# A change to a kernel

A Trainium2 kernel in raw Bass. Each change is traced through the code before it is run; then its result is given, and at the end why.

## The inputs

From the reference program:

~~~python
kernel_name = 'mk_metaformer_d1_conv_nhwc256_r4_6ef7ac'
~~~

The reference program's inputs, by name, type and shape:

~~~text
x: float32 [4, 48, 48, 64]
L0_conv_W_qkv: float32 [64, 192]
L0_conv_b_qkv: float32 [192]
L0_conv_W_proj: float32 [64, 64]
L0_conv_b_proj: float32 [64]
L0_ffn_router_w: float32 [8, 64]
L0_ffn_w1: float32 [8, 682, 64]
L0_ffn_w2: float32 [8, 64, 682]
L0_ffn_w3: float32 [8, 682, 64]
~~~

## The kernel

This version passes the check below. Parts that the changes do not touch are left out, as marked.

~~~python
from contextlib import ExitStack
import numpy as np
import concourse.bass as bass
from concourse import mybir
F32 = mybir.dt.float32
BF16 = mybir.dt.bfloat16
U32 = mybir.dt.uint32
U16 = mybir.dt.uint16
I32 = mybir.dt.int32
ALU = mybir.AluOpType
ACT = mybir.ActivationFunctionType
AX = mybir.AxisListType.X
P = 128
BATCH, SIDE, C = 4, 48, 64
HEADS, HD = 8, 8
WIN, DIL, SHIFT = 8, 2, 4
N = WIN * WIN
TOKENS = BATCH * SIDE * SIDE
TILES = TOKENS // P
PER_IMAGE = SIDE * SIDE // N
G = 4
GROUPS = TILES // G
QKV = 3 * C
E, H = 8, 682
FULL = H // P
REST = H - FULL * P
CHUNKS = FULL + 1
assert CHUNKS == 6
WCOLS = CHUNKS * P
RING = 3
SLOTS = 384
SUB = SLOTS // P
REGION = TOKENS + SLOTS
MAX_TILES = 2 * TOKENS // SLOTS + E
ROW = C + 2
EPS_C, EPS_T = 1e-6, 1e-5
BIG = -1.0e30
THIRD, THIRD_SHIFT = 171, 9
assert SUB == 3 and all(x * THIRD >> THIRD_SHIFT == x // SUB for x in range(TOKENS // P + SUB + 1))
MASKED_PER_IMAGE = PER_IMAGE // 3
MASK_TILE = BATCH * (PER_IMAGE - MASKED_PER_IMAGE) // 2
LAG_QKV, LAG_ROPE, LAG_TURN, LAG_KBD, LAG_V, LAG_SCORE, LAG_MAX, LAG_PT, LAG_PV, LAG_OT, LAG_PROJ = 1, 2, 2, 3, 3, 4, 5, 6, 7, 8, 8
FILL_GROUPS = 5
DRAIN_GROUPS = 4
LAST_UNMASKED = FILL_GROUPS + E - 1
assert (LAST_UNMASKED + 1) * G == MASK_TILE + LAG_SCORE
FIRST_TILES = 5 * G
K_IDENT, K_COS, K_SIN, K_PAIR, K_HEADMASK, K_VMASK, K_IOTA, K_BASE = 0, 128, 256, 384, 448, 456, 458, 466
K_COLS = 474
B_IDENT, B_TRI, B_ONES, B_MASK = 0, 128, 256, 384
B_COLS = 448
def build(nc, x_win, x_res, w_qkv, w_proj, router, w13, w2, kf, kb, tok_id, pad_rows, out):
    ctx = ExitStack()
    with ctx:
        def sb(name, shape, dt=F32):
            return ctx.enter_context(nc.sbuf_tensor(name, shape, dt))
        def sem(name):
            return ctx.enter_context(nc.semaphore(name))
        rows_dram = nc.dram_tensor("expert_rows", (E * REGION, ROW), U32, kind="Internal").ap()
# ... lines 60 to 68 left out
        tok_sb = sb("tok_sb", [P, TILES])
        pad_sb = sb("pad_sb", [P, SUB, ROW], U32)
        ident = consts[:, K_IDENT:K_IDENT + P]
# ... lines 72 to 136 left out
        til_m = sb("til_m", [P, E])
        ends_f = sb("ends_f", [P, E])
        zero8 = sb("zero8", [P, E])
        minus_half = sb("minus_half", [P, G])
        ends_i = sb("ends_i", [P, E], I32)
        padrow_f = sb("padrow_f", [P, E])
        padrow_i = sb("padrow_i", [P, E], I32)
        w13_sb = sb("w13_sb", [P, E, CHUNKS, P])
        xin = sb("xin", [P, SUB, C + ROW], U32)
        meta = sb("meta", [P, SUB, 2])
        meta_next = sb("meta_next", [P, SUB, 2])
        token = sb("token", [P, SUB], U32)
        xs = sb("xs", [P, SLOTS])
        gate_h = sb("gate_h", [P, RING, SLOTS])
        hid = sb("hid", [P, CHUNKS, SLOTS])
        y_t = sb("y_t", [P, SLOTS])
        y_a = sb("y_a", [P, SUB, C])
        y_out = sb("y_out", [P, SUB, C])
        banks = ctx.enter_context(nc.psum_tensor("bank", [P, 8, 512], F32))
        ps = [banks[:, i, :] for i in range(8)]
        ps_xt = ps[0][0:C, 0:P]
        ps_ot = ps[0][0:C, P:2 * P]
        ps_xn2t = ps[0][:, 2 * P:4 * P]
        ps_log = ps[0][:, 0:G * E]
        ps_qkv = [ps[1], ps[2]]
        ps_pos = ps[1][:, QKV + C + 2 * C:QKV + C + 2 * C + G * E]
        ps_turn = ps[3][:, 0:P + N]
        ps_score = [ps[4], ps[5]]
        ps_pt = ps[6]
        ps_pv = ps[7][:, 0:72]
        ps_proj = ps[7][:, 128:128 + C]
        ps_cnt = ps[7][:, 320:320 + E]
        ps_h = [ps[2 * r][:, 0:SLOTS] for r in range(RING)]
        ps_g = [ps[2 * r + 1][:, 0:SLOTS] for r in range(RING)]
        rest = banks[:, 2 * (FULL % RING):2 * (FULL % RING) + 2, 0:SLOTS // 2]
        ps_x = ps[6][:, 0:SLOTS]
        ps_yt = ps[6][:, 0:SLOTS]
        ps_y = ps[7][:, 0:SLOTS]
        c_in, cb_in = sem("float_consts_in"), sem("other_consts_in")
        x_in, res_in, rest_in = sem("first_x_in"), sem("first_residual_in"), sem("rest_in")
        s_half = sem("minus_half_set")
        s_dummy = sem("dummy_rows_stored")
        w_in, wr_in, we_in = sem("w_qkv_in"), sem("w_proj_and_router_in"), sem("expert_weights_in")
        init_s = sem("init_done")
        wext_s = sem("wext_done")
        s1sum, s1mean, s1c, s1sq, s1var, s1vare, s1rstd, s1xn = [sem("ln1_" + n) for n in ("sum", "mean", "c", "sq", "var", "vare", "rstd", "xn")]
        s_xt, s_xtc = sem("xt_ps"), sem("xt_sb")
        s_qkv, s_ropem, s_qkbd, s_vbd = sem("qkv_ps"), sem("rope_mul"), sem("qk_bd_done"), sem("v_bd_done")
# ... lines 185 to 195 left out
        s_z, s_gden, s_grec, s_gates = sem("z_two"), sem("gate_den"), sem("gate_rec"), sem("gates_done")
        s_chosen, s_members, s_gsum, s_counted, s_tstep = sem("chosen_done"), sem("members_done"), sem("group_sum"), sem("counted_done"), sem("tile_count_step")
        s_pos, s_place, s_place2, s_slotf, s_slotu = sem("pos_ps"), sem("place"), sem("place2"), sem("slot_f"), sem("slot_u")
        s_rows, s_meta = sem("rows_done"), sem("rows_meta")
        s_scat = sem("rows_scattered")
        s_pad = sem("pads_stored")
        s_cnt, s_tile = sem("count_ps"), sem("tile_counts")
        s_xin, s_x2, s_xs = sem("xin_in"), sem("x_ps"), sem("xs_sb")
        s_h, s_silu, s_hid = sem("h_and_g_ps"), sem("silu_done"), sem("hid_done")
        s_yc, s_ytsb, s_yt, s_ya = sem("y_ps"), sem("yt_sb"), sem("yt_ps"), sem("y_even_half")
        s_yout = [sem(f"y_out_{c}") for c in range(SUB)]
        s_added = [sem(f"y_added_{c}") for c in range(SUB)]
        s_held, s_meta_next = sem("meta_of_tail"), sem("meta_of_next")
        out_v = out[0:TOKENS, :].rearrange("(t p) c -> p t c", p=P)
        block = ctx.enter_context(nc.Block())
        def groups(eng, body):
            def ok(t):
                return not isinstance(t, int) or 0 <= t < TILES
            for g in range(FILL_GROUPS):
                body(g * G, ok, False)
            with eng.Fori(FILL_GROUPS * G, (LAST_UNMASKED + 1) * G, G) as b:
                body(b, ok, False)
            with eng.Fori((LAST_UNMASKED + 1) * G, TILES - G, G) as b:
                body(b, ok, True)
            for g in range(GROUPS - 1, GROUPS + DRAIN_GROUPS):
                body(g * G, ok, True)
        def tiles_of(tg):
            if isinstance(tg, int):
                return bass.ds(tg, G)
            return bass.ds(nc.s_assert_within(tg, 0, TILES - G, skip_runtime_bounds_check_because="the loops step through whole groups"), G)
        def after(eng, s, t, back, scale=1):
            v = (t - back + 1) * scale if scale != 1 else t - back + 1
            if not isinstance(v, int):
                eng.wait_ge(s, v)
            elif v > 0:
                eng.wait_ge(s, min(v, TILES * scale))
        def hold(eng):
            eng.nop(nofuse=True)
        @block.sync
        def _(sp):
            sp.dma_start(x_all[:, 0:FIRST_TILES, :], x_win[:, 0:FIRST_TILES, :]).then_inc(x_in, 16)
            sp.dma_start(consts[:], kf).then_inc(c_in, 16)
            sp.dma_start(wqkv_sb[:], w_qkv).then_inc(w_in, 16)
            for dst, src in ((constb[:].bitcast(U16), kb), (tok_sb[:], tok_id), (pad_sb[:], pad_rows)):
                sp.dma_start(dst, src).then_inc(cb_in, 16)
            for dst, src in ((wproj_sb[:], w_proj), (router_sb[:], router)):
                sp.dma_start(dst, src).then_inc(wr_in, 16)
            sp.dma_start(res_all[:, 0:FIRST_TILES, :], x_res[:, 0:FIRST_TILES, :]).then_inc(res_in, 16)
            sp.dma_start(x_all[:, FIRST_TILES:, :], x_win[:, FIRST_TILES:, :]).then_inc(rest_in, 16)
            sp.dma_start(res_all[:, FIRST_TILES:, :], x_res[:, FIRST_TILES:, :]).then_inc(rest_in, 16)
            sp.dma_start(w2_sb[:], w2).then_inc(we_in, 16)
            sp.dma_start(w13_sb[:], w13).then_inc(we_in, 16)
            sp.wait_ge(x_in, 16)
            sp.dma_start(out[TOKENS:TOKENS + SLOTS, :].rearrange("(c p) d -> p c d", p=P), x_all[:, 0:SUB, :]).then_inc(s_dummy, 16)
            def body(b, ok, masked):
                tg = b - 2 * G
                if ok(tg):
                    after(sp, s_t, tg, -(G - 1))
                    sp.dma_start(out_v[:, tiles_of(tg), :], res_all[:, tiles_of(tg), :]).then_inc(s_tout, 16)
            groups(sp, body)
            sp.wait_ge(s_tile, 2)
            for e in range(E):
                at = sp.value_load(padrow_i[0:1, e:e + 1], min_val=e * REGION, max_val=e * REGION + TOKENS)
                sp.dma_start(rows_dram[bass.ds(at, SLOTS), :].rearrange("(c p) r -> p c r", p=P),
                             pad_sb[:]).then_inc(s_pad, 16)
            sp.wait_ge(s_pad, 16 * E)
            sp.wait_ge(s_scat, 16 * 2 * TILES)
            start = 0
            for e in range(E):
                end = sp.value_load(ends_i[0:1, e:e + 1], min_val=e + 1, max_val=MAX_TILES)
                with sp.Fori(start, end) as n:
                    row0 = nc.s_assert_within((n - start) * SLOTS + e * REGION, e * REGION, e * REGION + TOKENS,
                                              skip_runtime_bounds_check_because="an expert's tiles hold at most all tokens")
                    sp.wait_ge(s_x2, n + 1)
                    sp.wait_ge(s_meta_next, n + 1)
                    tile_rows = rows_dram[bass.ds(row0, SLOTS), :].rearrange("(c p) r -> p c r", p=P)
                    sp.dma_start(xin[:, :, 0:C], tile_rows[:, :, 0:C]).then_inc(s_xin, 16)
                    sp.dma_start(xin[:, :, C:C + ROW], tile_rows).then_inc(s_xin, 16)
                start = end
            sp.wait_ge(s_x2, start + 1)
            sp.wait_ge(s_meta_next, start + 1)
            sp.dma_start(xin[:, :, 0:C], pad_sb[:, :, 0:C]).then_inc(s_xin, 16)
            sp.dma_start(xin[:, :, C:C + ROW], pad_sb[:]).then_inc(s_xin, 16)
            sp.wait_ge(s_tout, 16 * GROUPS)
            for c in range(SUB):
                sp.wait_ge(s_added[c], start * 16 + 32)
            hold(sp)
        @block.tensor
        def _(pe):
            pe.wait_ge(c_in, 16)
# ... lines 286 to 288 left out
            def step(b, j, ok, masked):
# ... lines 290 to 310 left out
                if ok(t):
# ... lines 312 to 317 left out
                    hold(pe)
                    pe.transpose(ps_ot, att[:, par, :], ident).then_inc(s_ot, 1)
                t, par = s - LAG_SCORE, (j - LAG_SCORE) % 2
                if ok(t):
# ... lines 322 to 356 left out
                if j == G - 1 and ok(tg):
# ... lines 358 to 362 left out
                    for g in range(1, G):
                        pe.matmul(ps_pos[:, g * E:G * E], ones_b, members[:, 0:G - g, :], start=False, stop=False)
                    pe.matmul(ps_pos, ones_b, counted[:].unsqueeze(1).to_broadcast([P, G, E]), start=False, stop=True).then_inc(s_pos, G)
                t, par = s - LAG_QKV, (j - LAG_QKV) % 2
                if ok(t):
# ... lines 368 to 379 left out
                if ok(t):
# ... lines 381 to 387 left out
                    hold(pe)
                    pe.transpose(ps_xt, xn[:, j, :], ident).then_inc(s_xt, 1)
            def body(b, ok, masked):
                if isinstance(b, int) and b == LAG_PROJ:
                    pe.wait_ge(wr_in, 32)
                    pe.wait_ge(cb_in, 48)
                for j in range(G):
                    step(b, j, ok, masked)
            groups(pe, body)
            pe.wait_ge(s_counted, TILES + G)
            after(pe, s_place, TILES - 1, 0)
            pe.matmul(ps_cnt, ones_b, counted[:], start=True, stop=True).then_inc(s_cnt, 1)
            def turn_rows(n):
                pe.wait_ge(s_xin, (n + 1) * 32)
                if not isinstance(n, int):
                    pe.wait_ge(s_yout[SUB - 1], n + 1)
                hold(pe)
                for c in range(SUB):
                    mm = pe.transpose(ps_x[:, c * P:(c + 1) * P],
                                      xin[:, c, 0:2 * C].bitcast(F32), ident)
                mm.then_inc(s_x2, 1)
            def hidden(n, e, c):
                q = n * CHUNKS + c
                if c == 0:
                    pe.wait_ge(s_xs, n + 1)
                pe.wait_ge(s_hid, q + 1)
                hold(pe)
                if c < FULL:
                    pe.matmul(ps_h[c % RING], w13_sb[0:C, e, c, :], xs[0:C, :], start=True, stop=True)
                    pe.matmul(ps_g[c % RING], w13_sb[C:2 * C, e, c, :], xs[C:2 * C, :], start=True, stop=True).then_inc(s_h, 1)
                else:
                    half = SLOTS // 2
                    pe.matmul(ps_h[c % RING][:, 0:half], w13_sb[0:C, e, c, :], xs[0:C, 0:half], start=True, stop=True)
                    pe.matmul(ps_g[c % RING][:, 0:half], w13_sb[C:2 * C, e, c, :], xs[C:2 * C, half:], start=True, stop=True).then_inc(s_h, 1)
            def down(n, e, pair_no):
                pe.wait_ge(s_hid, n * CHUNKS + (RING + 2 * pair_no + 2))
                hold(pe)
                for half in range(2):
                    c = 2 * pair_no + half
                    mm = pe.matmul(ps_y[half * C:(half + 1) * C, :], w2_sb[:, e, c, :], hid[:, c, :],
                                   start=(c < 2), stop=(c >= CHUNKS - 2))
                mm.then_inc(s_yc, 1)
            def turn_y(k):
                pe.wait_ge(s_ytsb, k + 1)
                hold(pe)
                for c in range(SUB):
                    mm = pe.transpose(ps_yt[:, c * P:(c + 1) * P], y_t[:, c * P:(c + 1) * P], ident)
                mm.then_inc(s_yt, 1)
            pe.wait_ge(we_in, 32)
            turn_rows(0)
            start = 0
            for e in range(E):
                end = pe.value_load(ends_i[0:1, e:e + 1], min_val=e + 1, max_val=MAX_TILES)
                with pe.Fori(start, end) as n:
                    hidden(n, e, 0)
                    hidden(n, e, 1)
                    turn_y(n)
                    hidden(n, e, 2)
                    hidden(n, e, 3)
                    down(n, e, 0)
                    hidden(n, e, 4)
                    hidden(n, e, 5)
                    turn_rows(n + 1)
                    down(n, e, 1)
                    down(n, e, 2)
                start = end
            turn_y(start)
        @block.scalar
        def _(act):
            act.wait_ge(c_in, 16)
            act.wait_ge(init_s, 4)
            def step(b, j, ok, masked):
                s = b + j
                t, par = s - LAG_OT, (j - LAG_OT) % 2
                if ok(t):
                    after(act, s_ot, t, 0)
                    after(act, s_proj, t, 2)
                    act.activation(att_t[0:C, par, :], ps_ot, ACT.Copy).then_inc(s_otc, 1)
                t, par = s - LAG_PT, (j - LAG_PT) % 2
                if ok(t):
                    after(act, s_pt, t, 0)
                    after(act, s_pv, t, 2)
                    act.activation(pt[:, par, :, :], ps_pt[:, :], ACT.Copy).then_inc(s_ptc, 1)
                t, par = s - LAG_V, (j - LAG_V) % 2
                if ok(t):
# ... lines 473 to 483 left out
                if ok(t):
                    after(act, s_turn, t, 0)
                    after(act, s_score, t, 2)
                    after(act, s_kbd, t, 2)
                    act.activation(qkt[:, par, :], ps_turn, ACT.Copy).then_inc(s_qktc, 1)
                tg = b - 3 * G
                if j == 1 and ok(tg):
                    after(act, s_x2t, tg, -(G - 1))
                    act.activation(xn2_t[:].rearrange("p a d -> p (a d)"), ps_xn2t, ACT.Copy).then_inc(s_x2tc, G)
                if j == 2 and ok(tg):
                    after(act, s_log, tg, -(G - 1))
                    after(act, s_idx, tg, 1)
                    act.activation(logits[:].rearrange("p a d -> p (a d)"), ps_log, ACT.Copy).then_inc(s_logc, G)
                t, par = s - LAG_MAX, (j - LAG_MAX) % 2
                if ok(t):
# ... lines 499 to 501 left out
                if ok(t):
                    after(act, s_xt, t, 0)
                    after(act, s_qkv, t, 2)
                    act.activation(xt[0:C, par, :, :].rearrange("p (w r) n -> p w r n", r=2),
                                   ps_xt.rearrange("p (w n) -> p w n", w=2).unsqueeze(2).to_broadcast([C, 2, 2, N]), ACT.Copy).then_inc(s_xtc, 1)
            def body(b, ok, masked):
                for j in range(G):
# ... lines 509 to 517 left out
                    if j == 1 and ok(tg):
                        after(act, s2xn, tg, -(G - 1))
                        after(act, s_rows, tg, 1)
                        act.activation(xkeep[:], xn2[:], ACT.Copy).then_inc(s_keep, G)
                    if j == 3 and ok(tg):
                        after(act, s_topd, tg, -(G - 1))
# ... lines 524 to 528 left out
            def copy_rows(n):
                act.wait_ge(s_x2, n + 2)
                act.activation(xs[:], ps_x, ACT.Copy).then_inc(s_xs, 1)
            copy_rows(0)
            start = 0
            for e in range(E):
                end = act.value_load(ends_i[0:1, e:e + 1], min_val=e + 1, max_val=MAX_TILES)
                with act.Fori(start, end) as n:
                    for c in range(CHUNKS):
                        act.wait_ge(s_h, n * CHUNKS + (c + 1))
                        hold(act)
                        if c < FULL:
                            mm = act.activation(gate_h[:, c % RING, :], ps_h[c % RING], ACT.Silu)
                        else:
                            mm = act.activation(gate_h[0:C, c % RING, :].rearrange("p (a t) -> p a t", a=2), rest[0:C], ACT.Silu)
                        mm.then_inc(s_silu, 1)
                    copy_rows(n + 1)
                    act.wait_ge(s_yc, (n + 1) * (CHUNKS // 2))
                    hold(act)
                    act.activation(y_t[:], ps_y, ACT.Copy).then_inc(s_ytsb, 1)
                start = end
        @block.vector
        def _(dve):
            dve.memset(xt[C:C + 1, :, :, :], 1.0).then_inc(init_s, 1)
            dve.memset(att_t[C:C + 1, :, :], 1.0).then_inc(init_s, 1)
            dve.memset(y_t[:], 0.0).then_inc(s_ytsb, 1)
            dve.memset(hid[C:2 * C, FULL, :], 0.0)
            dve.memset(qk_bd[:], 0.0).then_inc(init_s, 1)
            dve.memset(zero8[:], 0.0).then_inc(s_tile, 1)
            dve.memset(counted[:], 0.0).then_inc(s_counted, G)
            def ln1_total(tg):
                after(dve, s1mean, tg, 1)
                dve.reduce_sum(ln1_sum[:], x_all[:, tiles_of(tg), :], AX).then_inc(s1sum, G)
            def ln1_average(tg):
                after(dve, s1sum, tg, -(G - 1))
                after(dve, s1c, tg, 1)
                dve.tensor_scalar(ln1_mean[:], ln1_sum[:], 1.0 / C, None, ALU.mult).then_inc(s1mean, G)
            def ln1_squares(tg):
                after(dve, s1sq, tg, -(G - 1))
                dve.reduce_sum(ln1_var[:], ln1_sq[:], AX).then_inc(s1var, G)
            def ln1_variance(tg):
                after(dve, s1var, tg, -(G - 1))
                after(dve, s1rstd, tg, 1)
                dve.tensor_scalar(ln1_vare[:], ln1_var[:], 1.0 / C, EPS_C, ALU.mult, ALU.add).then_inc(s1vare, G)
            def ln2_total(tg):
                after(dve, s_t, tg, -(G - 1))
                dve.reduce_sum(ln2_sum[:], res_all[:, tiles_of(tg), :], AX).then_inc(s2sum, G)
            def ln2_average(tg):
                after(dve, s2sum, tg, -(G - 1))
                after(dve, s2c, tg, 1)
                dve.tensor_scalar(ln2_mean[:], ln2_sum[:], 1.0 / C, None, ALU.mult).then_inc(s2mean, G)
            def ln2_squares(tg):
                after(dve, s2sq, tg, -(G - 1))
                dve.reduce_sum(ln2_var[:], ln2_sq[:], AX).then_inc(s2var, G)
            def ln2_variance(tg):
                after(dve, s2var, tg, -(G - 1))
                after(dve, s2rstd, tg, 1)
                dve.tensor_scalar(ln2_vare[:], ln2_var[:], 1.0 / C, EPS_T, ALU.mult, ALU.add).then_inc(s2vare, G)
            def pick(tg):
                after(dve, s_logc, tg, -(G - 1))
                hold(dve)
                for g in range(G):
                    mm = dve.max(top[:, g, :], logits[:, g, :])
                mm.then_inc(s_max8, G)
            def pick_numbers(tg):
                after(dve, s_max8, tg, -(G - 1))
                hold(dve)
                for g in range(G):
                    mm = dve.max_index(top_i[:, g, :], top[:, g, :], logits[:, g, :])
                mm.then_inc(s_idx, G)
                after(dve, s_tope, tg, 1)
                dve.tensor_tensor(top_d[:], top[:], top[:, :, 0:1].to_broadcast([P, G, E]), ALU.subtract).then_inc(s_topd, G)
            def as_float(tg):
                after(dve, s_idx, tg, -(G - 1))
                dve.tensor_copy(top_if[:], top_i[:, :, 0:2]).then_inc(s_idxf, G)
            def mark_chosen(tg):
                after(dve, s_idxf, tg, -(G - 1))
                dve.tensor_tensor(chosen[:], iota8.unsqueeze(1).unsqueeze(1).to_broadcast([P, G, 2, E]),
                                  top_if[:].unsqueeze(3).to_broadcast([P, G, 2, E]), ALU.is_equal).then_inc(s_chosen, G)
            def mark_members(tg):
                after(dve, s_chosen, tg, -(G - 1))
                after(dve, s_pos, tg, 1)
                dve.tensor_tensor(members[:], chosen[:, :, 0, :], chosen[:, :, 1, :], ALU.add).then_inc(s_members, G)
            def sum_members(tg):
                after(dve, s_members, tg, -(G - 1))
                dve.wait_ge(s_counted, tg + G)
                dve.reduce_sum(group_sum[:], members[:].rearrange("p g e -> p e g"), AX).then_inc(s_gsum, G)
            def place_rows(tg):
                after(dve, s_pos, tg, -(G - 1))
                dve.wait_ge(s_counted, tg + G)
                after(dve, s_gsum, tg, -(G - 1))
                dve.tensor_tensor(place[:].rearrange("p g e -> p (g e)"), ps_pos, region_base.unsqueeze(1).to_broadcast([P, G, E]), ALU.add).then_inc(s_place, G)
                dve.tensor_tensor(counted[:], counted[:], group_sum[:], ALU.add).then_inc(s_counted, G)
            def keep_chosen(tg):
                after(dve, s_place, tg, -(G - 1))
                dve.tensor_tensor(place2[:], chosen[:], place[:].unsqueeze(2).to_broadcast([P, G, 2, E]), ALU.mult).then_inc(s_place2, G)
            def slots(tg):
                after(dve, s_place2, tg, -(G - 1))
                after(dve, s_slotu, tg, 1)
                dve.reduce_sum(slot_f[:], place2[:], AX).then_inc(s_slotf, G)
            def gate_sums(tg):
                after(dve, s_tope, tg, -(G - 1))
                dve.reduce_sum(zsum[:], top_e[:], AX)
                dve.reduce_sum(two[:], top_e[:, :, 0:2], AX).then_inc(s_z, G)
            def gate_divisor(tg):
                after(dve, s_z, tg, -(G - 1))
                dve.scalar_tensor_tensor(out=gden[:], in0=zsum[:], scalar=1e-9, in1=two[:], op0=ALU.mult, op1=ALU.add).then_inc(s_gden, G)
            def gate_reciprocal(tg):
                after(dve, s_gden, tg, -(G - 1))
                dve.reciprocal(grec[:], gden[:]).then_inc(s_grec, G)
            def gate_values(tg):
                after(dve, s_grec, tg, -(G - 1))
                after(dve, s_meta, tg, 1)
                dve.tensor_tensor(gates[:], top_e[:, :, 0:2], grec[:].unsqueeze(2).to_broadcast([P, G, 2]), ALU.mult).then_inc(s_gates, G)
            def step(b, j, ok):
# ... lines 644 to 697 left out
                if ok(t):
                    after(dve, s_max, t, 0)
                    after(dve, s_pt, t, 2)
                    dve.tensor_tensor(probs[:, par, :, :], sc, smax[:, par, :].unsqueeze(2).to_broadcast([P, HEADS, N]), ALU.subtract).then_inc(s_sub, 1)
                t, par = s - LAG_PROJ, (j - LAG_PROJ) % 2
                if ok(t):
                    after(dve, s_proj, t, 0)
                    dve.tensor_tensor(res_all[:, t, :], ps_proj, res_all[:, t, :], ALU.add).then_inc(s_t, 1)
                if j == 0 and ok(send):
                    gate_divisor(send)
# ... lines 708 to 712 left out
                if ok(t):
                    after(dve, s_qktc, t, 0)
                    after(dve, s_score, t, 2)
                    dve.tensor_tensor(k_bd[:, par, :, :], qkt[:, par, P:P + N].unsqueeze(1).to_broadcast([P, HEADS, N]),
                                      head_mask.unsqueeze(2).to_broadcast([P, HEADS, N]), ALU.mult).then_inc(s_kbd, 1)
                if j == 0 and ok(send):
                    gate_reciprocal(send)
# ... lines 720 to 744 left out
            dve.tensor_copy(dst[:, :, 0, :], src[:, :, 1, :])
            dve.tensor_copy(dst[:, :, 1, :], src[:, :, 0, :]).then_inc(wext_s, 1)
            ln1_squares(0)
            ln1_variance(0)
            dve.wait_ge(init_s, 4)
            def body(b, ok, masked):
                if isinstance(b, int) and b == FIRST_TILES - 2 * G:
                    dve.wait_ge(rest_in, 32)
                if isinstance(b, int) and b == LAG_PROJ:
                    dve.wait_ge(res_in, 16)
                for j in range(G):
                    step(b, j, ok)
# ... lines 757 to 759 left out
            dve.wait_ge(s_tstep, 1)
            dve.tensor_scalar(til_f[:], cnt_f[:], float(SLOTS - 1), None, ALU.add).then_inc(s_tstep, 1)
            dve.tensor_tensor(padrow_f[:], cnt_f[:], region_base, ALU.add).then_inc(s_tstep, 1)
            dve.wait_ge(s_tstep, 3)
            dve.tensor_copy(til_i[:], til_f[:]).then_inc(s_tstep, 1)
# ... lines 765 to 769 left out
            dve.wait_ge(s_tstep, 7)
            dve.tensor_scalar(til_m[:], til_f[:], float(THIRD), None, ALU.mult).then_inc(s_tstep, 1)
            dve.wait_ge(s_tstep, 8)
            dve.tensor_copy(til_i[:], til_m[:]).then_inc(s_tstep, 1)
# ... lines 774 to 776 left out
            dve.tensor_copy(til_f[:], til_s[:]).then_inc(s_tstep, 1)
            dve.wait_ge(s_tstep, 11)
            dve.tensor_scalar(til_m[:], til_f[:], 1.0, None, ALU.max).then_inc(s_tstep, 1)
            dve.wait_ge(s_tstep, 12)
            dve.tensor_tensor_scan(ends_f[:], til_m[:], zero8[:], 0.0, ALU.add, ALU.add).then_inc(s_tstep, 1)
            dve.wait_ge(s_tstep, 13)
            dve.tensor_copy(ends_i[:], ends_f[:]).then_inc(s_tile, 1)
            dve.engine_nop().then_inc(s_hid, RING)
            dve.engine_nop().then_inc(s_x2, 1)
            dve.engine_nop().then_inc(s_meta_next, 1)
            dve.tensor_copy(meta[:], pad_sb[:, :, C:ROW].bitcast(F32)).then_inc(s_held, 1)
            dve.memset(y_out[:], 0.0)
            for c in range(SUB):
                dve.tensor_copy(token[:, c:c + 1], pad_sb[:, c, ROW - 1:ROW].bitcast(F32)).then_inc(s_yout[c], 1)
            def tail(k):
                dve.wait_ge(s_yt, k + 1)
                dve.wait_ge(s_held, k + 1)
                hold(dve)
                y4 = ps_yt.rearrange("p (c h d) -> p c h d", h=2, d=C)
                gate = meta[:, :, 0:1]
                dve.tensor_tensor(y_a[:], y4[:, :, 0, :], gate.to_broadcast([P, SUB, C]), ALU.mult).then_inc(s_ya, 1)
                dve.wait_ge(s_ya, k + 1)
                for c in range(SUB):
                    dve.wait_ge(s_added[c], (k + 1) * 16)
                    hold(dve)
                    dve.tensor_copy(token[:, c:c + 1], meta[:, c, 1:2])
                    dve.scalar_tensor_tensor(out=y_out[:, c, :], in0=y4[:, c, 1, :], scalar=gate[:, c, :], in1=y_a[:, c, :],
                                             op0=ALU.mult, op1=ALU.add).then_inc(s_yout[c], 1)
            def keep_meta(n):
                dve.wait_ge(s_xin, (n + 1) * 32)
                dve.wait_ge(s_held, n + 1)
                hold(dve)
                dve.tensor_copy(meta_next[:], xin[:, :, 2 * C:C + ROW].bitcast(F32)).then_inc(s_meta_next, 1)
            def shift_meta(n):
                dve.wait_ge(s_meta_next, n + 2)
                dve.wait_ge(s_yout[SUB - 1], n + 2)
                hold(dve)
                dve.tensor_copy(meta[:], meta_next[:]).then_inc(s_held, 1)
            keep_meta(0)
            dve.wait_ge(s_tile, 2)
            start = 0
            for e in range(E):
                end = dve.value_load(ends_i[0:1, e:e + 1], min_val=e + 1, max_val=MAX_TILES)
                with dve.Fori(start, end) as n:
                    for c in range(CHUNKS):
                        dve.wait_ge(s_silu, n * CHUNKS + (c + 1))
                        hold(dve)
                        if c < FULL:
                            mm = dve.tensor_tensor(hid[:, c, :], gate_h[:, c % RING, :], ps_g[c % RING], ALU.mult)
                        else:
                            mm = dve.tensor_tensor(hid[0:C, c, :].rearrange("p (a t) -> p a t", a=2),
                                                   gate_h[0:C, c % RING, :].rearrange("p (a t) -> p a t", a=2), rest[C:2 * C], ALU.mult)
                        mm.then_inc(s_hid, 1)
                        if c == 1:
                            tail(n)
                        if c == 3:
                            shift_meta(n)
                            keep_meta(n + 1)
                start = end
            tail(start)
        @block.gpsimd
        def _(pool):
            pool.memset(minus_half[:], -0.5).then_inc(s_half, 1)
            pool.wait_ge(x_in, 16)
            pool.wait_ge(s_half, 1)
            def center(x, mean, c, sq, s_mean, s_c, s_sq, s_var, s_norm, tg):
                after(pool, s_mean, tg, -(G - 1))
                after(pool, s_norm, tg, 1)
                pool.tensor_tensor(c[:], x, mean[:].unsqueeze(2).to_broadcast([P, G, C]), ALU.subtract).then_inc(s_c, G)
                after(pool, s_c, tg, -(G - 1))
                after(pool, s_var, tg, 1)
                pool.tensor_tensor(sq[:], c[:], c[:], ALU.mult).then_inc(s_sq, G)
            def scale1(tg, half):
                a = half * 2
                if half == 0:
                    after(pool, s1vare, tg, -(G - 1))
                    pool.tensor_tensor(ln1_rstd[:], ln1_vare[:], minus_half[:], ALU.pow).then_inc(s1rstd, G)
                after(pool, s1rstd, tg, -(G - 1))
                after(pool, s_xt, tg - G + a + 1, 0)
                pool.tensor_tensor(xn[:, a:a + 2, :], ln1_c[:, a:a + 2, :], ln1_rstd[:, a:a + 2].unsqueeze(2).to_broadcast([P, 2, C]), ALU.mult).then_inc(s1xn, 2)
            def scatter(tg, picks):
                for i in picks:
                    pool.indirect_dma_start(rows_dram, bass.IndirectOffsetOnAxis(ap=slot_u[:, i // 2, i % 2:i % 2 + 1], axis=0),
                                            rows[:, i // 2, i % 2, :], None).then_inc(s_scat, 16)
            def fill_meta(tg):
                after(pool, s_scat, tg, 1, 32)
                after(pool, s_gates, tg, -(G - 1))
                after(pool, s_slotf, tg, -(G - 1))
                hold(pool)
                m = rows[:, :, :, C:ROW]
                pool.tensor_copy(m.bitcast(F32)[:, :, :, 0], gates[:])
                pool.tensor_copy(m.bitcast(F32)[:, :, :, 1], tok_sb[:, tiles_of(tg)].unsqueeze(2).to_broadcast([P, G, 2])).then_inc(s_meta, G)
                pool.tensor_copy(slot_u[:], slot_f[:]).then_inc(s_slotu, G)
                after(pool, s_slotu, tg, -(G - 1))
                after(pool, s_meta, tg, -(G - 1))
                after(pool, s_rows, tg, -(G - 1))
                hold(pool)
            center(x_all[:, 0:G, :], ln1_mean, ln1_c, ln1_sq, s1mean, s1c, s1sq, s1var, s1xn, 0)
            scale1(0, 0)
            scale1(0, 1)
            def body(b, ok, masked):
# ... lines 878 to 881 left out
                for j in range(G):
# ... lines 883 to 888 left out
                    if j == 0 and ok(tg):
# ... lines 890 to 893 left out
                        after(pool, s_keep, tg, 1)
                        pool.tensor_tensor(xn2[:], ln2_c[:], ln2_rstd[:].unsqueeze(2).to_broadcast([P, G, C]), ALU.mult).then_inc(s2xn, G)
                    tg = b + G
                    if j == 1 and ok(tg):
# ... lines 898 to 906 left out
            def add_rows(k):
                for c in range(SUB):
                    pool.wait_ge(s_yout[c], k + 1)
                    if isinstance(k, int):
                        after(pool, s_added[c], k, 1, 16)
                    hold(pool)
                    pool.indirect_dma_start(out, bass.IndirectOffsetOnAxis(ap=token[:, c:c + 1], axis=0),
                                            y_out[:, c, :], None, compute_op=ALU.add).then_inc(s_added[c], 16)
            pool.wait_ge(s_tout, 16 * GROUPS)
            pool.wait_ge(s_dummy, 16)
# ... lines 917 to 934 left out
    src, dst = [], []
# ... lines 936 to 947 left out
def constants():
    kf = np.zeros((P, K_COLS), np.float32)
# ... lines 950 to 965 left out
    kf[:, K_IOTA:K_IOTA + E] = np.arange(E)
    kf[:, K_BASE:K_BASE + E] = np.arange(E) * REGION
    kb = np.zeros((P, B_COLS), np.float32)
    kb[:, B_IDENT:B_IDENT + P] = np.eye(P)
    kb[:, B_TRI:B_TRI + P] = np.arange(P)[:, None] < np.arange(P)[None, :]
    kb[:, B_ONES:B_ONES + P] = 1
    region = np.digitize(np.arange(N) // WIN, (WIN // 2, WIN // 2 + SHIFT // DIL))
    kb[:, B_MASK:B_MASK + N] = np.where(region[tok][:, None] != region[None, :], BIG, 0)
    tok_id = (np.arange(TILES)[None, :] * P + np.arange(P)[:, None]).astype(np.float32)
    pad = np.zeros((P, SUB, ROW), np.float32)
    pad[:, :, ROW - 1] = TOKENS + np.arange(SUB)[None, :] * P + np.arange(P)[:, None]
    return kf, (kb.view(np.uint32) >> 16).astype(np.uint16), tok_id, pad.view(np.uint32)
def kernel(x, L0_conv_W_qkv, L0_conv_b_qkv, L0_conv_W_proj, L0_conv_b_proj, L0_ffn_router_w, L0_ffn_w1, L0_ffn_w2, L0_ffn_w3):
    import concourse.bacc as bacc
    from concourse.bass_utils import run_bass_kernel_spmd
    x = np.asarray(x)
    src, dst = window_order()
    flat = x.reshape(TOKENS, C)
    w1, w2, w3 = (np.asarray(a) for a in (L0_ffn_w1, L0_ffn_w2, L0_ffn_w3))
    w13 = np.zeros((2, C, E, CHUNKS, P), np.float32)
    for which, w in enumerate((w1, w3)):
        for c in range(FULL):
            w13[which, :, :, c, :] = w[:, c * P:(c + 1) * P, :].transpose(2, 0, 1)
        w13[:, :, :, FULL, which * C:which * C + REST] = w[:, FULL * P:, :].transpose(2, 0, 1)
    w2t = np.zeros((P, E, CHUNKS, C), np.float32)
    for c in range(CHUNKS):
        k = min(P, H - c * P)
        w2t[0:k, :, c, :] = w2[:, :, c * P:c * P + k].transpose(2, 0, 1)
    router = np.zeros((P, 2 * E), np.float32)
    router[0:C, 0:E] = np.asarray(L0_ffn_router_w).T
    router[C:2 * C, E:2 * E] = np.asarray(L0_ffn_router_w).T
    kf, kb, tok_id, pad = constants()
    arrays = {
        "x_win": flat[src].reshape(TILES, P, C).transpose(1, 0, 2).copy(), "x_res": flat[dst].reshape(TILES, P, C).transpose(1, 0, 2).copy(),
        "w_qkv": np.concatenate([np.asarray(L0_conv_W_qkv), np.asarray(L0_conv_b_qkv)[None, :]], 0),
        "w_proj": np.concatenate([np.asarray(L0_conv_W_proj), np.asarray(L0_conv_b_proj)[None, :]], 0),
        "router": router, "w13": w13.reshape(P, E, CHUNKS, P), "w2": w2t, "kf": kf, "kb": kb, "tok_id": tok_id, "pad_rows": pad,
    }
    nc = bacc.Bacc("TRN2", target_bir_lowering=False, num_devices=1)
    args = {n: nc.dram_tensor(n, a.shape, mybir.dt.from_np(a.dtype), kind="ExternalInput").ap() for n, a in arrays.items()}
    out = nc.dram_tensor("out", (TOKENS + SLOTS, C), F32, kind="ExternalOutput").ap()
    build(nc, out=out, **args)
    r = run_bass_kernel_spmd(nc, [arrays], core_ids=[0])
    rows = np.asarray(r.results[0]["out"])
    y = np.empty((TOKENS, C), np.float32)
    y[dst] = rows[0:TOKENS]
    return y.reshape(x.shape)
~~~

## The check

Each version is built for the chip and then run in the instruction-level simulator with its race detector on. The run must end, and the outputs must be finite and agree with the reference within bounds. A version can fail by a data race, a semaphore race, a deadlock, NaN or inf, wrong values, a read of memory that it has not written, or a refusal by the build. The simulator fills memory that was never written with NaN and refuses most reads of bytes that still belong to an earlier tile. The race detector takes semaphore waits and drains, with what follows from them, as order. Queue order serves between TensorE's matmuls and transposes, except in the row-tile case below; on another engine it does not order a compute instruction's write after an earlier compute instruction's read, whatever the distance. It also counts as data races, when nothing orders them, two engines on one PSUM bank and 32-partition quadrant, reads included; two matmuls from different row tiles of one tiling mode into one bank and quadrant; and two Pool instructions in which different Q7 cores both read or both write the same 16 partitions, the cores being counted from each operand's start partition. A wait on an engine's compute instruction covers its earlier compute instructions. Most reads of SBUF or PSUM bytes last written under another tensor's name are refused, padding included.

## Change 1, to the kernel above

~~~diff
--- before.py
+++ after.py
@@ -143,14 +143,13 @@
         padrow_i = sb("padrow_i", [P, E], I32)
         w13_sb = sb("w13_sb", [P, E, CHUNKS, P])
         xin = sb("xin", [P, SUB, C + ROW], U32)
-        meta = sb("meta", [P, SUB, 2])
-        meta_next = sb("meta_next", [P, SUB, 2])
+        meta = sb("meta", [P, MAX_TILES + 2, SUB, 2], U32)
         token = sb("token", [P, SUB], U32)
         xs = sb("xs", [P, SLOTS])
         gate_h = sb("gate_h", [P, RING, SLOTS])
         hid = sb("hid", [P, CHUNKS, SLOTS])
-        y_t = sb("y_t", [P, SLOTS])
-        y_a = sb("y_a", [P, SUB, C])
+        y_t = sb("y_t", [C, SLOTS])
+        y_odd = sb("y_odd", [C, SLOTS])
         y_out = sb("y_out", [P, SUB, C])
         banks = ctx.enter_context(nc.psum_tensor("bank", [P, 8, 512], F32))
         ps = [banks[:, i, :] for i in range(8)]
@@ -170,8 +169,8 @@
         ps_g = [ps[2 * r + 1][:, 0:SLOTS] for r in range(RING)]
         rest = banks[:, 2 * (FULL % RING):2 * (FULL % RING) + 2, 0:SLOTS // 2]
         ps_x = ps[6][:, 0:SLOTS]
-        ps_yt = ps[6][:, 0:SLOTS]
         ps_y = ps[7][:, 0:SLOTS]
+        ps_yt = [ps[6][:, SLOTS:SLOTS + C], ps[6][:, SLOTS + C:SLOTS + 2 * C], ps[7][:, SLOTS:SLOTS + C]]
         c_in, cb_in = sem("float_consts_in"), sem("other_consts_in")
         x_in, res_in, rest_in = sem("first_x_in"), sem("first_residual_in"), sem("rest_in")
         s_half = sem("minus_half_set")
@@ -202,10 +201,10 @@
         s_cnt, s_tile = sem("count_ps"), sem("tile_counts")
         s_xin, s_x2, s_xs = sem("xin_in"), sem("x_ps"), sem("xs_sb")
         s_h, s_silu, s_hid = sem("h_and_g_ps"), sem("silu_done"), sem("hid_done")
-        s_yc, s_ytsb, s_yt, s_ya = sem("y_ps"), sem("yt_sb"), sem("yt_ps"), sem("y_even_half")
+        s_yc, s_yodd, s_ytsb, s_yt = sem("y_ps"), sem("y_odd_half_sb"), sem("y_sum_sb"), sem("yt_ps")
         s_yout = [sem(f"y_out_{c}") for c in range(SUB)]
         s_added = [sem(f"y_added_{c}") for c in range(SUB)]
-        s_held, s_meta_next = sem("meta_of_tail"), sem("meta_of_next")
+        s_kept = sem("meta_kept")
         out_v = out[0:TOKENS, :].rearrange("(t p) c -> p t c", p=P)
         block = ctx.enter_context(nc.Block())
         def groups(eng, body):
@@ -267,13 +266,13 @@
                     row0 = nc.s_assert_within((n - start) * SLOTS + e * REGION, e * REGION, e * REGION + TOKENS,
                                               skip_runtime_bounds_check_because="an expert's tiles hold at most all tokens")
                     sp.wait_ge(s_x2, n + 1)
-                    sp.wait_ge(s_meta_next, n + 1)
+                    sp.wait_ge(s_kept, n + 1)
                     tile_rows = rows_dram[bass.ds(row0, SLOTS), :].rearrange("(c p) r -> p c r", p=P)
                     sp.dma_start(xin[:, :, 0:C], tile_rows[:, :, 0:C]).then_inc(s_xin, 16)
                     sp.dma_start(xin[:, :, C:C + ROW], tile_rows).then_inc(s_xin, 16)
                 start = end
             sp.wait_ge(s_x2, start + 1)
-            sp.wait_ge(s_meta_next, start + 1)
+            sp.wait_ge(s_kept, start + 1)
             sp.dma_start(xin[:, :, 0:C], pad_sb[:, :, 0:C]).then_inc(s_xin, 16)
             sp.dma_start(xin[:, :, C:C + ROW], pad_sb[:]).then_inc(s_xin, 16)
             sp.wait_ge(s_tout, 16 * GROUPS)
@@ -399,8 +398,6 @@
             pe.matmul(ps_cnt, ones_b, counted[:], start=True, stop=True).then_inc(s_cnt, 1)
             def turn_rows(n):
                 pe.wait_ge(s_xin, (n + 1) * 32)
-                if not isinstance(n, int):
-                    pe.wait_ge(s_yout[SUB - 1], n + 1)
                 hold(pe)
                 for c in range(SUB):
                     mm = pe.transpose(ps_x[:, c * P:(c + 1) * P],
@@ -431,7 +428,7 @@
                 pe.wait_ge(s_ytsb, k + 1)
                 hold(pe)
                 for c in range(SUB):
-                    mm = pe.transpose(ps_yt[:, c * P:(c + 1) * P], y_t[:, c * P:(c + 1) * P], ident)
+                    mm = pe.transpose(ps_yt[c], y_t[:, c * P:(c + 1) * P], ident[0:C, 0:C])
                 mm.then_inc(s_yt, 1)
             pe.wait_ge(we_in, 32)
             turn_rows(0)
@@ -439,17 +436,12 @@
             for e in range(E):
                 end = pe.value_load(ends_i[0:1, e:e + 1], min_val=e + 1, max_val=MAX_TILES)
                 with pe.Fori(start, end) as n:
-                    hidden(n, e, 0)
-                    hidden(n, e, 1)
+                    for c in range(CHUNKS):
+                        hidden(n, e, c)
                     turn_y(n)
-                    hidden(n, e, 2)
-                    hidden(n, e, 3)
-                    down(n, e, 0)
-                    hidden(n, e, 4)
-                    hidden(n, e, 5)
                     turn_rows(n + 1)
-                    down(n, e, 1)
-                    down(n, e, 2)
+                    for pair_no in range(CHUNKS // 2):
+                        down(n, e, pair_no)
                 start = end
             turn_y(start)
         @block.scalar
@@ -543,9 +535,10 @@
                             mm = act.activation(gate_h[0:C, c % RING, :].rearrange("p (a t) -> p a t", a=2), rest[0:C], ACT.Silu)
                         mm.then_inc(s_silu, 1)
                     copy_rows(n + 1)
+                    act.wait_ge(s_ytsb, n + 1)
                     act.wait_ge(s_yc, (n + 1) * (CHUNKS // 2))
                     hold(act)
-                    act.activation(y_t[:], ps_y, ACT.Copy).then_inc(s_ytsb, 1)
+                    act.activation(y_odd[:], ps_y[C:2 * C, :], ACT.Copy).then_inc(s_yodd, 1)
                 start = end
         @block.vector
         def _(dve):
@@ -783,35 +776,32 @@
             dve.tensor_copy(ends_i[:], ends_f[:]).then_inc(s_tile, 1)
             dve.engine_nop().then_inc(s_hid, RING)
             dve.engine_nop().then_inc(s_x2, 1)
-            dve.engine_nop().then_inc(s_meta_next, 1)
-            dve.tensor_copy(meta[:], pad_sb[:, :, C:ROW].bitcast(F32)).then_inc(s_held, 1)
+            dve.engine_nop().then_inc(s_kept, 1)
+            dve.tensor_copy(meta[:, 0, :, :].bitcast(U16), pad_sb[:, :, C:ROW].bitcast(U16))
             dve.memset(y_out[:], 0.0)
             for c in range(SUB):
-                dve.tensor_copy(token[:, c:c + 1], pad_sb[:, c, ROW - 1:ROW].bitcast(F32)).then_inc(s_yout[c], 1)
+                dve.tensor_copy(token[:, c:c + 1].bitcast(U16), pad_sb[:, c, ROW - 1:ROW].bitcast(U16)).then_inc(s_yout[c], 1)
+            def keep_meta(n):
+                dve.wait_ge(s_xin, (n + 1) * 32)
+                hold(dve)
+                slot = n + 1 if isinstance(n, int) else bass.ds(nc.s_assert_within(n + 1, 0, MAX_TILES + 1, skip_runtime_bounds_check_because="one slot for each tile"), 1)
+                dst = meta[:, slot, :, :] if isinstance(n, int) else meta[:, slot, :, :].rearrange("p a s w -> p (a s) w")
+                dve.tensor_copy(dst.bitcast(U16), xin[:, :, 2 * C:C + ROW].bitcast(U16)).then_inc(s_kept, 1)
             def tail(k):
                 dve.wait_ge(s_yt, k + 1)
-                dve.wait_ge(s_held, k + 1)
+                dve.wait_ge(s_kept, k + 1)
                 hold(dve)
-                y4 = ps_yt.rearrange("p (c h d) -> p c h d", h=2, d=C)
-                gate = meta[:, :, 0:1]
-                dve.tensor_tensor(y_a[:], y4[:, :, 0, :], gate.to_broadcast([P, SUB, C]), ALU.mult).then_inc(s_ya, 1)
-                dve.wait_ge(s_ya, k + 1)
+                slot = bass.ds(nc.s_assert_within(k, 0, MAX_TILES + 1, skip_runtime_bounds_check_because="one slot for each tile"), 1)
                 for c in range(SUB):
                     dve.wait_ge(s_added[c], (k + 1) * 16)
                     hold(dve)
-                    dve.tensor_copy(token[:, c:c + 1], meta[:, c, 1:2])
-                    dve.scalar_tensor_tensor(out=y_out[:, c, :], in0=y4[:, c, 1, :], scalar=gate[:, c, :], in1=y_a[:, c, :],
-                                             op0=ALU.mult, op1=ALU.add).then_inc(s_yout[c], 1)
-            def keep_meta(n):
-                dve.wait_ge(s_xin, (n + 1) * 32)
-                dve.wait_ge(s_held, n + 1)
+                    dve.tensor_copy(token[:, c:c + 1].bitcast(U16), meta[:, slot, c, 1:2].rearrange("p a w -> p (a w)").bitcast(U16))
+                    gate = meta[:, slot, c, 0:1].rearrange("p a w -> p (a w)").bitcast(F32)
+                    dve.tensor_tensor(y_out[:, c, :], ps_yt[c], gate.to_broadcast([P, C]), ALU.mult).then_inc(s_yout[c], 1)
+            def sum_halves(n):
+                dve.wait_ge(s_yodd, n + 1)
                 hold(dve)
-                dve.tensor_copy(meta_next[:], xin[:, :, 2 * C:C + ROW].bitcast(F32)).then_inc(s_meta_next, 1)
-            def shift_meta(n):
-                dve.wait_ge(s_meta_next, n + 2)
-                dve.wait_ge(s_yout[SUB - 1], n + 2)
-                hold(dve)
-                dve.tensor_copy(meta[:], meta_next[:]).then_inc(s_held, 1)
+                dve.tensor_tensor(y_t[:], y_odd[:], ps_y[0:C, :], ALU.add).then_inc(s_ytsb, 1)
             keep_meta(0)
             dve.wait_ge(s_tile, 2)
             start = 0
@@ -827,11 +817,9 @@
                             mm = dve.tensor_tensor(hid[0:C, c, :].rearrange("p (a t) -> p a t", a=2),
                                                    gate_h[0:C, c % RING, :].rearrange("p (a t) -> p a t", a=2), rest[C:2 * C], ALU.mult)
                         mm.then_inc(s_hid, 1)
-                        if c == 1:
-                            tail(n)
-                        if c == 3:
-                            shift_meta(n)
-                            keep_meta(n + 1)
+                    tail(n)
+                    keep_meta(n + 1)
+                    sum_halves(n)
                 start = end
             tail(start)
         @block.gpsimd
@@ -865,7 +853,7 @@
                 hold(pool)
                 m = rows[:, :, :, C:ROW]
                 pool.tensor_copy(m.bitcast(F32)[:, :, :, 0], gates[:])
-                pool.tensor_copy(m.bitcast(F32)[:, :, :, 1], tok_sb[:, tiles_of(tg)].unsqueeze(2).to_broadcast([P, G, 2])).then_inc(s_meta, G)
+                pool.tensor_copy(m[:, :, :, 1], tok_sb[:, tiles_of(tg)].unsqueeze(2).to_broadcast([P, G, 2])).then_inc(s_meta, G)
                 pool.tensor_copy(slot_u[:], slot_f[:]).then_inc(s_slotu, G)
                 after(pool, s_slotu, tg, -(G - 1))
                 after(pool, s_meta, tg, -(G - 1))
@@ -972,9 +960,9 @@
     region = np.digitize(np.arange(N) // WIN, (WIN // 2, WIN // 2 + SHIFT // DIL))
     kb[:, B_MASK:B_MASK + N] = np.where(region[tok][:, None] != region[None, :], BIG, 0)
     tok_id = (np.arange(TILES)[None, :] * P + np.arange(P)[:, None]).astype(np.float32)
-    pad = np.zeros((P, SUB, ROW), np.float32)
+    pad = np.zeros((P, SUB, ROW), np.uint32)
     pad[:, :, ROW - 1] = TOKENS + np.arange(SUB)[None, :] * P + np.arange(P)[:, None]
-    return kf, (kb.view(np.uint32) >> 16).astype(np.uint16), tok_id, pad.view(np.uint32)
+    return kf, (kb.view(np.uint32) >> 16).astype(np.uint16), tok_id, pad
 def kernel(x, L0_conv_W_qkv, L0_conv_b_qkv, L0_conv_W_proj, L0_conv_b_proj, L0_ffn_router_w, L0_ffn_w1, L0_ffn_w2, L0_ffn_w3):
     import concourse.bacc as bacc
     from concourse.bass_utils import run_bass_kernel_spmd
~~~

### Trace

1. Hunks in order.
 - `meta` becomes `[P, MAX_TILES + 2, SUB, 2]` U32; `meta_next` goes. `y_t` shrinks to 64 partitions, `y_odd` replaces `y_a`.
 - `ps_yt` becomes three 64-column pieces: bank 6 columns 384:448 and 448:512, bank 7 columns 384:448.
 - Semaphores: `s_yodd` and `s_kept` come in; `s_ya`, `s_held`, `s_meta_next` go.
 - SP waits `s_kept` before loading `xin`.
 - `turn_rows` loses its wait on `s_yout[SUB - 1]`.
 - `turn_y` transposes 64-row pieces with `ident[0:C, 0:C]`.
 - The PE loop becomes six `hidden`, `turn_y(n)`, `turn_rows(n + 1)`, three `down`.
 - ACT copies the odd half to `y_odd`, after `s_ytsb`.
 - DVE: meta and token are copied as U16, `tail` is a single multiply per piece, `sum_halves` is added, and `tail`, `keep_meta`, `sum_halves` follow all six chunks.
 - Pool writes the token as an integer; `pad` is built as uint32.

2. Space. MAX_TILES = 2·9216/384 + 8 = 56, so `meta` takes 58·3·2·4 = 1392 bytes against 48 before. `y_odd` takes 1536 against 768 for `y_a`; `y_t` still reserves 1536. Growth is about 2.1 KB. The total cannot be formed from the printed lines.

3. Meta indices and counts. The nop gives `s_kept` = 1 and `keep_meta(m)` brings it to m+2, writing slot m+1. `tail(k)` reads slot k after `s_kept >= k + 1`, the count of `keep_meta(k-1)`. Slot 0 is filled from `pad_sb`. Middle trip n=20: `tail(20)` reads slot 20, tile 19's meta, and `y_t` then holds tile 19. Even at n=55, the most that `max_val=MAX_TILES` allows, `keep_meta(56)` writes slot 57 of 58, in bounds. Slot 0's copy has no increment, but the later `s_yout[c]` increments lead to Pool and back through `s_added[c]`, for which `tail(0)` waits. Ordered.

4. Dtypes. `xin[:, :, 2 * C:C + ROW]` is columns 128:130, two words, four U16 per piece; the destination is `[P, 3, 4]` after the rearrange. Shapes match, and a U16 copy of small integers is exact. The pad token and `tok_id` are now both integers in the row, `tok_id` written by the Pool copy into U32, and `token` copies them raw. The gate is bitcast to F32, and a pad gate is zero bits. Each DVE instruction has one PSUM input: `ps_yt[c]` with an SBUF gate, and `ps_y[0:C, :]` with `y_odd`. No fault there.

5. `y_t` and `y_odd` cycle. The memset sets `s_ytsb` = 1, which admits `turn_y(0)`. ACT at trip n waits `s_ytsb >= n + 1`, so `sum_halves(n-1)` has finished with `y_odd`. `sum_halves(n)` waits `s_yodd >= n + 1`, which follows `s_yc >= 3(n+1)`, which follows `turn_y(n)` on PE, so `y_t` is free. `down(n)` follows `turn_y(n)`, which waited for `sum_halves(n-1)`, so `ps_y` is free of its last reader. ACT and DVE reads of bank 7 are in series through `s_yodd`. All closed.

6. Can the loop deadlock? `hidden(n, e, 5)` waits `s_hid` 6n+6, which is chunk 2 of the same trip (3 + 6n + 3). `turn_rows(n+1)` needs `s_xin` (n+2)·32; SP's load of tile n+1 needs `s_x2 >= n + 2` from `turn_rows(n)` and `s_kept >= n + 2` from `keep_meta(n)`, both of trip n-1 or the prologue. No cycle among the printed lines. Some of Pool's final loop is left out; the diff does not alter it.

7. Now the removed wait. Before, `turn_rows(n+1)` waited `s_yout[SUB - 1] >= n + 2`, that is 1 from the setup plus one for each tail through `tail(n)`. It therefore held PE's write of bank 6 until DVE had read `ps_yt`. Question: does disjointness of columns replace it? `ps_x` is `ps[6][:, 0:SLOTS]`; `ps_yt[0]` and `ps_yt[1]` are `ps[6][:, SLOTS:...]`. The bytes differ but the bank is the same, and both use all 128 partitions, so all four quadrants coincide. The Trainium skill's page on PSUM says that two engines on one bank and quadrant collide whatever the columns, reads included.

8. Is an order supplied elsewhere? Trip n=0: PE issues `turn_y(0)`, giving `s_yt` = 1, then `turn_rows(1)`, which waits only `s_xin >= 64`. SP loads tile 1 after `s_x2 >= 2` (`turn_rows(0)`) and `s_kept >= 2` (`keep_meta(0)`), both before the loop. DVE's `tail(0)` starts after `s_yt >= 1`, `s_kept >= 1` and `s_added[c] >= 16`, and reads bank 6 for c=0 and c=1. Nothing makes `turn_rows(1)` wait for `tail(0)`: `keep_meta(1)`, which comes after that tail, gates the load of tile 2, not that of tile 1. In the other direction, `tail(0)` does not wait for `s_x2` = 3 from `turn_rows(1)`. The two are unordered.

9. The same question for a middle trip, n=20: `turn_rows(21)` waits `s_xin` = 704, whose load needed `s_kept` = 22 from `keep_meta(20)` in trip 19. `tail(20)` is later in DVE's program than `keep_meta(20)`, so that wait does not cover it. The same collision repeats. At the final trip the pad load plays tile `start`, with the same counts.

10. Bank 7. `tail(n)` reads `ps_yt[2]` in `ps[7]`, while `down(n, e, 0)` writes `ps_y` in `ps[7][:, 0:SLOTS]` over partitions 0:64 and 64:128. The down waits are `s_hid` 6n+5, 6n+7 and 6n+9; the last is chunk 5, issued by DVE before `tail(n)`. None covers the tail. A second unordered pair.

11. ACT. `copy_rows(n + 1)` waits `s_x2 >= n + 3` and reads bank 6 as soon as `turn_rows(n+1)` is done. `tail(n)` may be reading `ps_yt[0]` then, and nothing orders ACT with it. Read against read still counts. A third pair.

12. Remaining places. `turn_y(n+1)` rewrites `ps_yt` only after its own wait `s_ytsb >= n + 2`, met by `sum_halves(n)`, which follows `tail(n)` on DVE; closed. `turn_y(n)` against ACT's `copy_rows(n)` in bank 6 is closed by `pe.wait_ge(s_xs, n + 1)`. The transposes of K=64 use only row tile 0 in banks 6 and 7, so no pair of row tiles meets there.

13. Weighing. Indexing, dtypes and semaphore counts hold, and no illegal operand was found. The bank 6 pair of step 8 exists from the first trip on every schedule, since no wait orders it; steps 10 and 11 repeat the fault. At least eight trips run, so it will be met. The forecast is a data race by PSUM bank conflict, first between `turn_rows(n + 1)` or `down(n, e, 0)` on PE and `tail(n)` on DVE.

Verdict before the run: it fails with a data race (chance of passing: 4 in 100).

### Result

The version failed with a data race.

~~~text
PsumBankConflict: PSUM bank conflict (core 0): DVE READ(bank) and the earlier PE WRITE(bank) both use PSUM bank 6, partitions 0-31, and nothing orders them: the earlier instruction is PE instruction #1720 and engine DVE is only synchronized with PE instructions through #1717.
Prior Instruction I-2269 :  PE Matmult out=[dt.float32@bank_set+3328:[[4096, 128], [1, 128]]] in=[dt.float32@consts_set:[[474, 128], [1, 128]], dt.float32@xin_set+260:[[390, 128], [1, 128]]] start_tensor_calc=True stop_tensor_calc=True is_transpose=True tile_size=(128, 128) tile_position=(0, 0)  update:S[x_ps]++1
Current Instruction I-5678 : DVE TensorTensor out=[dt.float32@y_out_set:[[192, 128], [1, 64]]] in=[dt.float32@bank_set+3456:[[4096, 128], [1, 64]], dt.float32@meta_set:R[DVE_tmp_5681][[348, 128], [0, 64]]] op=AluOpType.mult  update:S[y_out_0]++1
~~~

## Trying a fix

Steps 7 and 8 already found this. PE #1720 writes element 3328, bank 6 column 256: the third transpose of `turn_rows(n + 1)`. The DVE multiply reads 3456, column 384: `ps_yt[0]` in `tail(n)`, covered on PE only through #1717. PE must wait for `s_yout[SUB - 1]` before that write.

~~~diff
--- before.py
+++ after.py
@@ -440,4 +440,5 @@
                         hidden(n, e, c)
                     turn_y(n)
+                    pe.wait_ge(s_yout[SUB - 1], n + 2)
                     turn_rows(n + 1)
                     for pair_no in range(CHUNKS // 2):
~~~

Setup gives `s_yout[SUB - 1]` one and `tail(n)` brings it to n + 2, so every bank 6 and bank 7 read of the tail precedes `turn_rows(n + 1)`, the three `down` calls and, through `s_x2`, ACT's `copy_rows(n + 1)`. No deadlock follows: the tail needs `turn_y(n)`, six finished chunks and Pool's earlier add, none of which needs the waiting PE work. A fault hidden behind the first, perhaps in the dynamic `meta` slots, remains the main risk. Chance of passing: 88 in 100.

The patched version passed the check.

The pass confirms that the printed wait orders the tail's reads before PE's writes and ACT's copies in banks 6 and 7; the patched version was not run on a chip. It is a cure. It gives up overlap of `tail(n)` with `turn_rows(n + 1)` and the three `down` calls. Moving `ps_yt` off banks 6 and 7 would not be enough alone: `hidden` writes the other six banks, and the first three `hidden` calls of the next trip wait for nothing that follows `tail(n)`. The forecast's word on Pool's earlier add rests partly on left-out lines.

## Why change 1 failed

The deciding rule is from the Trainium skill's page on PSUM: two engines on one bank and quadrant collide whatever the columns, reads included. In the passing kernel the wait on `s_yout[SUB - 1]` held `turn_rows(n + 1)` until `tail(n)` had finished, and bank 7 held no `ps_yt`. The page measures the hardware error and wrong reads, so an overlap would harm a chip (not run).

The trace in hindsight. Steps 7 and 8 decided it.

Step 5 is false in "ACT and DVE reads of bank 7 are in series through `s_yodd`. All closed." That semaphore orders `sum_halves(n)` and what follows it on DVE, not `tail(n)`. `tail(n)` also reads bank 7, through `ps_yt[2]`, and ACT's `y_odd` copy waits for `s_yc` and `s_ytsb`, neither of which covers `tail(n)` in the failing version: one more unordered pair, which step 10 does not add.

The message does not name the pairs of steps 10 and 11. In the patched version the one wait orders both of them and the step 5 pair as well, since `down`, `s_x2` and `s_yc` all come after it on PE. Step 3 leans on left-out calls of `add_rows`.

To carry over. When a PSUM tile moves into spare columns of a bank another engine uses, or a wait is dropped because columns are disjoint, check order by bank and quadrant for every writer and reader, ACT included.
